# Graph convolution, then tensor-product edge messages, with row normalisation

A Trainium2 kernel in raw Bass, and a series of changes to it. Each change is traced through the code, then its result is given.

The Pool engine gathers source rows by indirect DMA into two buffers `xg[k]`, first from `y_d` for layer 0 and then from `x1_d` for layer 1. The vector engine builds one-hot destination matrices, and the tensor engine multiplies the rows by them to form sums in PSUM, which the vector engine adds into `sumT`. In layer 1 the tensor engine also makes the edge weights in `ps_bank`, the scalar engine applies the ReLU and copies scalar features, and the vector engine forms products and messages chunk by chunk. `sums_to_rows` turns finished groups of sums into node rows in `ps_rows`, which `fetch_rows` reads for normalisation. Named semaphores order every hand-over, including reuse of PSUM banks, and `all_near` selects between an unrolled near path and a looped far path.

## The inputs

The reference program's inputs, by name, type and shape:

~~~text
x: float32 [12500, 32]
src: int32 [212500]
dst: int32 [212500]
edge_attr_32: float32 [212500, 32]
edge_attr_4: float32 [212500, 4]
L1_gnn_W1: float32 [32, 64]
L1_gnn_b1: float32 [64]
L1_gnn_W2: float32 [64, 256]
L1_gnn_b2: float32 [256]
L1_gnn_si_w0: float32 [8, 8]
L1_gnn_si_w1: float32 [8, 8]
~~~

## The kernel

This version passes the check below. Parts that the changes do not touch are left out, as marked.

~~~python
import math
from contextlib import ExitStack
import concourse.bass as bass
from concourse import mybir
F32 = mybir.dt.float32
BF16 = mybir.dt.bfloat16
F16 = mybir.dt.float16
I32 = mybir.dt.int32
ALU = mybir.AluOpType
ACT = mybir.ActivationFunctionType
AX_X = mybir.AxisListType.X
RMAX = bass.bass_isa.ReduceOp.max
P = 128
TPG = 4
GPC = 4
TPC = TPG * GPC
SPC = 2
TPS = TPC // SPC
SW = 76
TWIN = 11
UT = 11
QUARTERS = 4
QUARTER = TPC // QUARTERS
UPP = 8
DVE_TILES = (5,)
CPP = 5
UW = 104
D3 = 96
RANGES = 3
HR = 33
HB = 14
KR = 5
OHS = P + 2
LR = 15
GB = 14
SLACK = 40
WIDE = 512
D = 32
MUL = 8
HID = 64
WN = 4 * MUL * MUL
DM = 8 * MUL
ALPHA = 0.25
C110 = 1.0 / 3.0 ** 0.5
SI_SCALE = 1.0 / MUL ** 0.5
EPS = 1e-5
def gnn_program(nc, x_d, src_d, dst_d, first_d, efT_d, sh_d, w1_d, b1_d, w2_d, si_d, out_d):
    n_out = out_d.shape[0]
    NPAD = x_d.shape[0]
    NP = NPAD // P
    CHUNKS = src_d.shape[0]
    TILES = CHUNKS * TPC
    GROUPS = CHUNKS * GPC
    WIDES = -(-(n_out + SW) // WIDE)
    SUMW = WIDES * WIDE
    NC = P
    SKIPS = -(-NP * D // WIDE)
    PAIRS = CHUNKS // 2
    PT = CPP * TPC + UPP * UT
    PATTERNS = -(-TILES // PT)
    U = PATTERNS * UPP
    DT = U * UT
    CG = (TILES - DT) // TPC
    LAST = TILES - UPP * UT
    REGULAR = (PATTERNS - 1) * PT
    RW = HR * TWIN
    LW = -(-RANGES * RW // 4) * 4
    RISE = n_out / CHUNKS
    NG = NP // GB
    HBS = NP // HB
    SPLITS = 2
    SC = NP // SPLITS
    SHARES = UT - 1
    HPC = GPC // 2
# ... lines 75 to 77 left out
    def dve_evicts(i):
        return len(DVE_TILES) * (i // UT) + sum(t < i % UT for t in DVE_TILES)
    def act_evicts(i):
        return i - dve_evicts(i)
    def chunk_tile(n):
        return n // CPP * PT + n % CPP * TPC
    def unit_tile(u):
        return (u // UPP * PT + CPP * TPC if u < U - UPP else LAST) + u % UPP * UT
    SRC_LOADS = sum(1 + (unit_tile(n * UPP) % TPC != 0) + ((unit_tile(n * UPP) + UPP * UT) % TPC != 0)
                    for n in range(PATTERNS))
    def chunk_turn(n):
        return U * (n + 1) // CG
    def chunks_of(u):
        return [n for n in range(CG) if chunk_turn(n) == u]
    def last_chunk_of(g):
        return CHUNKS - 1 if g == NG - 1 else min(CHUNKS - 1, math.ceil((GB * P * (g + 1) + SLACK) / RISE) - 1)
    def turn_of(g):
        tiles = TPC * (last_chunk_of(g) + 1)
        unit = max(u for u in range(U) if unit_tile(u) < tiles)
        chunk = max(n for n in range(CG) if chunk_tile(n) < tiles)
        return max(unit + 2, chunk_turn(chunk) + 1)
    def pace_slots():
        per_chunk = U * UT / CG
        slots = []
        for m in range(QUARTERS * (CG - 2)):
            u, t = divmod(int(per_chunk * (m / QUARTERS + 1)) + 2, UT)
            slots.append((u, min(max(t, 1), UT - 2)))
        return slots
    paced = pace_slots()
    assert len(set(paced)) == len(paced) and all(1 <= u <= U for u, _ in paced)
    groups_at = {turn_of(g): g for g in range(NG)}
    assert len(groups_at) == NG
    def tile_of(slot):
        return slot // 2 + slot % 2 * TPS
    def slot_of(tile):
        return tile % TPS * 2 + tile // TPS
    def counted_tiles(row):
        return (row[:, 0:REGULAR].rearrange("p (n q) -> p n q", q=PT)[:, :, CPP * TPC:PT], row[:, LAST:TILES])
    def counted_places(t):
        return t[:, 0:DT - UPP * UT].rearrange("p (n q) -> p n q", q=UPP * UT), t[:, DT - UPP * UT:DT]
    ctx = ExitStack()
    with ctx:
        def sb(name, shape, dt=F32):
            return ctx.enter_context(nc.sbuf_tensor(name, shape, dt))
        def sem(name):
            return ctx.enter_context(nc.semaphore(name))
        y_d = nc.dram_tensor("scaled_x_table", (NPAD, D), F32).ap()
        x1_d = nc.dram_tensor("x1_table", (NPAD, D), F32).ap()
        x_sb = sb("x_sb", [P, NP, D])
        CW = HR * RANGES * P // 2
# ... lines 128 to 233 left out
        ps = ctx.enter_context(nc.psum_tensor("ps", [P, 8, 512], F32))
# ... lines 235 to 284 left out
        s_place = sem("s_place")
        s_placed = sem("s_placed")
        s_far = sem("s_far")
        s_high_part = sem("s_high_part")
        s_mid_part = sem("s_mid_part")
        s_mlane = sem("s_mlane")
        s_shp = sem("s_shp")
        s_low_part = sem("s_low_part")
        s_rest = sem("s_rest")
        s_ohlow = sem("s_ohlow")
        s_spread = sem("s_spread")
        s_count = sem("s_count")
        s_evict = sem("s_evict")
        s_evict_d = sem("s_evict_d")
        s_apply = sem("s_apply")
        s_dense = sem("s_dense")
        s_dacc = sem("s_dacc")
        s_blank = sem("s_blank")
        s_ohs = sem("s_ohs")
        s_pace = sem("s_pace")
        s_turned = sem("s_turned")
        s_turnedc = sem("s_turnedc")
        s_piece = sem("s_piece")
        s_pick = sem("s_pick")
        s_xrow = sem("s_xrow")
        s_edge = [sem(f"s_edge{k}") for k in range(2)]
# ... lines 311 to 340 left out
        def blocks_of(t, g):
            return t[:, g * GB:(g + 1) * GB, :]
        x_flat = x_sb[:].rearrange("p h f -> p (h f)")
        def skip_pieces(q):
            return [(c, min(P, NP * D - c)) for c in range(q * WIDE, min(NP * D, (q + 1) * WIDE), P)]
# ... lines 346 to 348 left out
        def _(sp):
# ... lines 350 to 356 left out
            sp.dma_start(unit_first[:, 0:U - UPP].rearrange("o (n v) -> o n v", v=UPP),
                         first_row[0][:, :, 0::UT],
                         allow_slow_non_contiguous=True).then_inc(s_din, 16)
            sp.dma_start(unit_first[:, U - UPP:U], first_row[1][:, 0::UT],
                         allow_slow_non_contiguous=True).then_inc(s_din, 16)
            for n in range(PATTERNS):
                to = dsrc[:, n * UPP * UT:(n + 1) * UPP * UT]
# ... lines 364 to 436 left out
        def _(pool):
# ... lines 438 to 475 left out
            def gather(layer, k, i, rows, table):
                loads = SPC if layer == 0 else 1
                pool.wait_ge(s_idx[layer][k], 16 * loads * i + 16 * loads)
                if not isinstance(i, int) or i:
                    if layer == 0:
                        pool.wait_ge(s_sum[0], 2 * i + k - 1)
                    else:
                        pool.wait_ge(s_ft, 2 * (2 * i + k - 1))
                        pool.wait_ge(s_scal, 2 * (2 * i + k - 1))
                elif layer == 0:
                    pool.wait_ge(s_table[0], 16 * SPLITS)
                else:
                    pool.wait_ge(s_sum[0], CG)
                    pool.wait_ge(s_table[1], 16 * NG)
                pool.sem_inc(s_begun[layer], 1)
                for t in range(TPC):
                    if layer == 0 and t % QUARTER == 0 and (not isinstance(i, int) or i):
                        pool.wait_ge(s_pace, QUARTERS * (2 * i + k - 2) + t // QUARTER + 1)
                        pool.sem_inc(s_begun[0], 1)
                    tile = t if layer == 0 else tile_of(t)
                    pool.indirect_dma_start(
                        rows[k][:, t, :], None, table,
                        bass.IndirectOffsetOnAxis(ap=idx[k][:, tile:tile + 1], axis=0),
                    ).then_inc(s_g[layer][k], 16)
            for layer, rows, source, pairs in ((0, xg, y_d, CG // 2), (1, xg, x1_d, PAIRS)):
                for k in range(2):
                    gather(layer, k, 0, rows, source)
                with pool.Fori(1, pairs) as i:
                    for k in range(2):
                        gather(layer, k, i, rows, source)
                if layer == 0:
                    gather(0, 0, CG // 2, rows, source)
        @block.scalar
        def _(act):
            def clear_sums(layer):
                act.activation(sumT[layer], zero_b[0:sumT[layer].shape[0], 0:1].to_broadcast([sumT[layer].shape[0], SUMW]),
                               ACT.Copy).then_inc(s_zero, 1)
            act.wait_ge(s_bounds, 2)
            for v, places_of in enumerate((rel_tile, rel_b[:])):
# ... lines 515 to 527 left out
            act.wait_ge(s_scaled, SPLITS)
            act.activation(table[:, :, 0:D], blocks, ACT.Copy).then_inc(s_high_part, 1)
            def middle_part():
                act.wait_ge(s_rest, 1)
                act.activation(table[:, :, D:2 * D], blocks, ACT.Copy).then_inc(s_mid_part, 1)
            def evict(u, t):
                i = u * UT + t
# ... lines 535 to 540 left out
                act.activation(counts[u % 2][:, :, t * TWIN:(t + 1) * TWIN].rearrange("p (r h) w -> p r h w", r=RANGES),
                               ps_ring[i % 2].rearrange("p r (h w) -> p r h w", w=TWIN),
                               ACT.Copy).then_inc(s_evict, 1)
            def take_rows(u):
                act.wait_ge(s_apply, u + 1)
                if u >= 1:
                    act.wait_ge(s_placed, u)
                    act.wait_ge(s_dsb, u)
                act.activation(rows_u[:], ps_dense, ACT.Copy).then_inc(s_dsb, 1)
            def deviations(layer, g):
                cut = slice(g * GB, (g + 1) * GB)
                act.wait_ge(s_var[layer], g + 1)
                act.activation(std[:, cut], var[:, cut], ACT.Sqrt, bias=eps[:], scale=1.0 / D).then_inc(s_std[layer], 1)
            def all_deviations(layer):
                act.wait_ge(s_last[layer], 1)
                act.wait_ge(s_std[layer], NG - 1)
                act.activation(std[:], var[:], ACT.Sqrt, bias=eps[:], scale=1.0 / D).then_inc(s_std[layer], 1)
# ... lines 558 to 568 left out
            all_deviations(0)
            act.wait_ge(s_tr[0], NG)
            clear_sums(1)
            for q in range(SKIPS):
                parts_of = skip_pieces(q)
                act.wait_ge(s_xt, q + 1)
                act.activation(x1T[q % 2][0:parts_of[-1][1], 0:P * len(parts_of)], ps_xt[0:parts_of[-1][1], 0:P * len(parts_of)],
                               ACT.Copy).then_inc(s_xtc, 1)
                act.wait_ge(s_si, q + 1)
                if q == 0:
                    act.wait_ge(s_table[1], 16 * NG)
                a, b = parts_of[0][0], sum(parts_of[-1])
                act.activation(x_flat[:, a:b], ps_si[:, 0:b - a], ACT.Copy).then_inc(s_sic, 1)
            def rectify(q):
                act.wait_ge(s_h, q + 1)
                if q >= 2:
                    act.wait_ge(s_w, 2 * (q - 1))
                act.activation(hT[q % 2][:], ps_h2, ACT.Relu, bias=b1[:]).then_inc(s_relu, 1)
            def scalars(n):
                k = n % 2
                act.wait_ge(s_g[1][k], 16 * TPC * (n // 2 + 1))
                if n >= 2:
                    act.wait_ge(s_prod, 2 * GPC * (n - 1))
                act.activation(feat[k][:, :, 0::2, :], xg[k][:, :, 0:MUL].unsqueeze(2).to_broadcast([P, TPC, 2, MUL]),
                               ACT.Copy).then_inc(s_scal, 1)
                act.activation(vec[k][:].rearrange("p t m i -> p t i m"),
                               xg[k][:, :, MUL:D].rearrange("p t (i m) -> p t i m", m=3), ACT.Copy).then_inc(s_scal, 1)
            act.wait_ge(s_win, 128)
            act.wait_ge(s_w2x, 11)
            act.wait_ge(s_b2, 9)
            late = {n + 3: g for n, g in rows_at.items()}
            for n in range(CHUNKS):
                rectify(HPC * n)
                scalars(n)
                rectify(HPC * n + 1)
                if n in late:
                    deviations(1, late[n])
            all_deviations(1)
        @block.tensor
        def _(pe):
            ohhi_v = ohhi[:, 0:NP * TPC].rearrange("p (c t) -> p c t", t=TPC)
            ohlo_v = ohlo[:, 0:NC * TPC].rearrange("p (c t) -> p c t", t=TPC)
# ... lines 611 to 613 left out
            for n in range(CHUNKS):
# ... lines 615 to 619 left out
                if n % 4 == 3:
                    mm.then_inc(s_tmm, 1)
            pe.wait_ge(s_near, 1)
            all_near = pe.value_load(near[0:1, 0:1], min_val=0, max_val=1)
            pe.matmul(ps_deg, zero_b[:], zero_b[:, 0:NP], start=True, stop=False)
            with pe.If(all_near == 1):
                for i in range(TWIN):
                    a, b = ((ohhi_v, ohlo_v), (ohhi_w, ohlo_w))[i % 2]
                    pe.wait_ge(s_ndoh, 3 * i + 10)
                    for t in range(TPC):
                        mm = pe.matmul(ps_deg, b[0:CHUNKS, :, t], a[0:CHUNKS, :, t], start=False, stop=False)
                    mm.then_inc(s_ndmm, 1)
            with pe.Else():
                with pe.Fori(0, PAIRS) as i:
                    for k, (a, b) in enumerate(((ohhi_v, ohlo_v), (ohhi_w, ohlo_w))):
                        pe.wait_ge(s_doh, 4 * i + 2 * k + 6)
                        for t in range(TPC):
                            mm = pe.matmul(ps_deg, b[:, :, t], a[:, :, t], start=False, stop=False)
                        mm.then_inc(s_dmm, 1)
            pe.matmul(ps_deg, zero_b[:], zero_b[:, 0:NP], start=False, stop=True).then_inc(s_degree, 1)
            pe.wait_ge(s_maxdeg, 1)
            pe.wait_ge(s_tile_at, 2)
            pe.transpose(ps_pos, node_at, ident[0:U, 0:U]).then_inc(s_tile_at, 1)
            chunks_in, units_in, groups_out = [0], [0], [0]
            def wait_sums_bank():
                if chunks_in[0]:
                    pe.wait_ge(s_acc[0], SPC * chunks_in[0])
                if units_in[0]:
                    pe.wait_ge(s_dacc, units_in[0])
                if groups_out[0]:
                    pe.wait_ge(s_ld[0], groups_out[0])
            def window_sums(n):
                k = n % 2
                pe.wait_ge(s_g[0][k], 16 * TPC * (n // 2 + 1))
                pe.wait_ge(s_oh[0], n + 1)
                wait_sums_bank()
                chunks_in[0] += 1
                for t in range(TPC):
                    mm = pe.matmul(ps_sum[0][:, t // TPS, :], xg[k][:, t, :], oh[0][k][:, t, :],
                                   start=(t % TPS == 0), stop=(t % TPS == TPS - 1))
                mm.then_inc(s_sum[0], 1)
            def message_sums(n, tiles=range(TPS)):
                k = n % 2
                if tiles[0] == 0:
                    pe.wait_ge(s_msg, 2 * n + 2)
                    pe.wait_ge(s_oh[1], n + 1)
                    if n >= 1:
                        pe.wait_ge(s_acc[1], SPC * n)
                for t in tiles:
                    mm = pe.matmul(ps_pair, msg[k][:, SPC * t:SPC * (t + 1), :].rearrange("p s f -> p (s f)"), oh[1][k][:, t::TPS, :],
                                   start=(t == 0), stop=(t == TPS - 1))
                if tiles[-1] == TPS - 1:
                    mm.then_inc(s_sum[1], 1)
            def wide_sums(layer, rows, n, landed):
                HALVES = TPC // 2
                with pe.Fori(0, WIDES) as v:
                    if layer == 0:
                        pe.wait_ge(*landed)
                    else:
                        pe.wait_ge(s_msg, 2 * n + 2)
                    for m in range(HALVES):
                        pe.wait_ge(s_woh[layer], n * (WIDES * HALVES) + v * HALVES + m + 1)
                        for t in range(2):
                            row = 2 * m + t if layer == 0 else slot_of(2 * m + t)
                            mm = pe.matmul(ps_wide[layer], rows[:, row, :], wide_oh[layer][:, t, :],
                                           start=(m == 0 and t == 0), stop=(m == HALVES - 1 and t == 1))
                        mm.then_inc(s_wmm[layer], 1)
                pe.wait_ge(s_wmm[layer], (n + 1) * (WIDES * HALVES) + 1)
                pe.sem_inc(s_sum[layer], 1)
            def sums_to_rows(layer, g, gathered, dense, blocks=range(GB)):
                if blocks[0] == 0:
                    pe.wait_ge(s_acc[layer], SPC * gathered)
                    if layer == 0:
                        pe.wait_ge(s_dacc, dense)
                        groups_out[0] += 1
                    if g >= 1:
                        pe.wait_ge(s_ld[layer], g)
                for b in blocks:
                    col = (g * GB + b) * P
                    mm = pe.matmul(ps_rows[layer][:, b * D:(b + 1) * D], sumT[layer][:, col:col + P],
                                   parts[0:D3, :] if layer == 0 else places[:], start=True, stop=True)
                if blocks[-1] == GB - 1:
                    mm.then_inc(s_tr[layer], 1)
            def count_tile(i):
                pe.wait_ge(s_spread, i + 1)
                if i >= 2:
                    if (i - 2) % UT in DVE_TILES:
                        pe.wait_ge(s_evict_d, dve_evicts(i - 1))
                    else:
                        pe.wait_ge(s_evict, act_evicts(i - 1))
                for r in range(RANGES):
                    mm = pe.matmul(ps_ring[i % 2][:, r, :], ohlow[:, i % LR, 0:P], spread[i % KR][:, r * RW:(r + 1) * RW],
                                   start=True, stop=True)
                mm.then_inc(s_count, 1)
            def apply_counts(u, share):
                if share == 0:
# ... lines 716 to 721 left out
                    if u >= 1:
                        pe.wait_ge(s_dsb, u)
                for h in range(NP * share // SHARES, NP * (share + 1) // SHARES):
                    mm = pe.matmul(ps_dense, counts[u % 2][:, h, :], table[:, h, :], start=(h == 0), stop=(h == NP - 1))
                if share == SHARES - 1:
                    mm.then_inc(s_apply, 1)
                elif (u + 1, share + 1) in paced:
                    mm.then_inc(s_pace, 1)
            def place_unit(u):
                pe.wait_ge(s_dsb, u + 1)
                pe.wait_ge(s_place, u + 1)
                wait_sums_bank()
                units_in[0] += 1
                pe.matmul(ps_unit, rows_u[:], place_u[:], start=True, stop=True).then_inc(s_placed, 1)
            def turn(u):
                for t in range(UT):
# ... lines 738 to 748 left out
            def pick_rows(tile):
                pe.wait_ge(s_ohs, tile * 2 + 3)
                pe.matmul(ps_low, ohlow[:, 0, 0:P], ident_b[:], start=True, stop=True).then_inc(s_turned, 1)
                pe.wait_ge(s_turnedc, tile + 1)
                for j in range(HBS):
                    if j >= 4:
                        pe.wait_ge(s_pick, tile * (2 * HBS) + 2 * (j - 4) + 1)
                    for v in range(3):
                        mm = pe.matmul(ps_piece[j], ohlowT, table[:, j * HB:(j + 1) * HB, v * D:(v + 1) * D],
                                       start=(v == 0), stop=(v == 2))
                    mm.then_inc(s_piece, 1)
            with pe.If(all_near == 1):
                pe.wait_ge(s_pos, 1)
                for u in range(U + 2):
                    turn(u)
            with pe.Else():
                pe.wait_ge(s_key, 7)
                pe.wait_ge(s_pos, 1)
                for b in range(7):
                    for c in range(WIDE // P):
                        mm = pe.matmul(ps[:, b, c * P:(c + 1) * P], zero_b[:], zero_b[:], start=True, stop=True)
                mm.then_inc(s_blank, 1)
                pe.wait_ge(s_blank, 1)
                pe.sem_inc(s_apply, U)
                pe.sem_inc(s_placed, U)
                pe.sem_inc(s_count, DT)
                pe.sem_inc(s_pace, QUARTERS * (CG - 2))
                pe.wait_ge(s_evict, act_evicts(DT))
                pe.wait_ge(s_dsb, U)
                for k in range(2):
                    wide_sums(0, xg[k], k, (s_g[0][k], 16 * TPC))
                with pe.Fori(1, CG // 2) as i:
                    for k in range(2):
# ... lines 782 to 793 left out
            for q in range(SKIPS):
                if q >= 1:
                    pe.wait_ge(s_xtc, q)
                for b, (c, w) in enumerate(skip_pieces(q)):
                    mm = pe.transpose(ps_xt[0:w, b * P:(b + 1) * P], x_flat[:, c:c + w], ident[:])
                mm.then_inc(s_xt, 1)
                pe.wait_ge(s_xtc, q + 1)
                if q >= 1:
                    pe.wait_ge(s_sic, q)
                for b, (c, w) in enumerate(skip_pieces(q)):
                    mm = pe.matmul(ps_si[:, b * P:b * P + w], x1T[q % 2][0:w, b * P:(b + 1) * P], si[0:w, 0:w],
                                   start=True, stop=True)
                mm.then_inc(s_si, 1)
            pe.wait_ge(s_sic, SKIPS)
            def hidden_pair(n, k, m, edges, first):
                if m == 0:
                    pe.wait_ge(s_edge[k], edges)
                if not first:
                    pe.wait_ge(s_relu, HPC * n + m)
                pe.matmul(ps_h2, w1[:, 2 * m:2 * m + 2, :].rearrange("p g h -> p (g h)"), efT[k][:],
                          start=True, stop=True).then_inc(s_h, 1)
            def weights(n, j, first=False):
                if not first:
                    pe.wait_ge(s_prod, 2 * (GPC * n + j - 1))
                for v in range(2):
                    pe.matmul(ps_bank[j % 2][v], ones_b[:],
                              b2p[:].rearrange("p h f -> p (h f)"), start=True, stop=False)
                pe.wait_ge(s_relu, HPC * n + j // 2 + 1)
                for v in range(2):
                    t = j % 2 * 2 + v
                    mm = pe.matmul(ps_bank[j % 2][v], hT[j // 2][:, t * P:(t + 1) * P],
                                   w2t[:].rearrange("p h c o i -> p (h c o i)"), start=False, stop=True)
                mm.then_inc(s_w, 1)
            def message_rows(n):
                return msg[n % 2]
            def chunk(n, k, edges, at, sums, pieces=1):
                hidden_pair(n, k, 0, edges, at == 0)
                weights(n, 0, at == 0)
                weights(n, 1, at == 0)
                hidden_pair(n, k, 1, edges, False)
                if at and pieces == 2:
                    sums(n - 1, range(0, TPS // 2))
                weights(n, 2)
                weights(n, 3)
                if at and pieces == 2:
                    sums(n - 1, range(TPS // 2, TPS))
                elif at:
                    sums(n - 1)
            with pe.If(all_near == 1):
                for n in range(CHUNKS):
                    chunk(n, n % 2, 32 * (n // 2) + 32, n,
                          message_sums, 2)
                    if n in rows_at:
                        sums_to_rows(1, rows_at[n], n - 1, 0, range(0, GB // 2))
                    if n - 1 in rows_at:
                        sums_to_rows(1, rows_at[n - 1], n - 2, 0, range(GB // 2, GB))
                message_sums(CHUNKS - 1)
                sums_to_rows(1, NG - 1, CHUNKS, 0)
            with pe.Else():
                for k in range(2):
                    chunk(k, k, 32, k, lambda m: wide_sums(1, message_rows(m), m, None))
                with pe.Fori(1, PAIRS) as i:
                    for k in range(2):
                        chunk(2 * i + k, k, 32 * i + 32, 2, lambda m: wide_sums(1, msg[1 - k], m, None))
                wide_sums(1, message_rows(CHUNKS - 1), CHUNKS - 1, None)
                for g in range(NG):
                    sums_to_rows(1, g, CHUNKS, 0)
        @block.vector
        def _(dve):
            steps = [0]
            def step(ins):
# ... lines 865 to 870 left out
            dve.tensor_tensor(rel_b[:].rearrange("p (m t) -> p m t", t=TPS), dst_i[:].rearrange("p (m t) -> p m t", t=TPS),
                              first_of.to_broadcast([P, CHUNKS * SPC, TPS]), ALU.subtract).then_inc(s_rel, 1)
            dve.wait_ge(s_pool_c, 1)
            step(dve.tensor_copy(lane_f[:], lane_i[:]))
# ... lines 875 to 913 left out
            dve.tensor_tensor(node_at[:, 0:UT * TWIN].rearrange("u (t w) -> u t w", w=TWIN),
                              tile_at.unsqueeze(2).to_broadcast([U, UT, TWIN]),
                              lane_f[0:U, 0:TWIN].unsqueeze(1).to_broadcast([U, UT, TWIN]), ALU.add).then_inc(s_tile_at, 1)
            dve.wait_ge(s_span, 1)
            step(dve.tensor_reduce(near_f[:, 0:1], spans[:], AX_X, ALU.max))
# ... lines 919 to 925 left out
            def halves(t, k):
                return t[:, 2048 * k:2048 * (k + 1)].rearrange("p (c t) -> p c t", t=TPC)
# ... lines 928 to 987 left out
            for q in range(SPLITS):
                c = slice(q * SC, (q + 1) * SC)
                dve.tensor_tensor(blocks[:, c, :], x_sb[:, c, :],
                                  dinv[:, c].unsqueeze(2).to_broadcast([P, SC, D]), ALU.mult).then_inc(s_scaled, 1)
            dve.memset(var[:], 1.0).then_inc(s_key, 1)
            dve.wait_ge(s_src, 16 * SRC_LOADS)
# ... lines 994 to 1024 left out
            for v in range(3):
                dve.wait_ge(s_b2, 3 * v + 2)
                part = slice(32 * v, 32 * v + 1)
                dve.tensor_copy(b2p[part], b2f[part].unsqueeze(1).to_broadcast([1, 2, WN])).then_inc(s_b2, 1)
                if v < 2:
                    dve.tensor_copy(b2h, b2f).then_inc(s_b2, 1)
                    dve.wait_ge(s_b2, 3 * v + 4)
                    dve.tensor_tensor(b2f, b2f, b2h, ALU.subtract).then_inc(s_b2, 1)
            def tiles(t, first, count):
                if isinstance(first, int):
                    return t[:, first:first + count]
                return t[:, bass.ds(first, count)]
            def one_hots(layer, n):
                k = n % 2
                if n >= 2:
                    dve.wait_ge(s_sum[layer], n - 1)
                a = chunk_tile(n) if layer == 0 else n * TPC
                spans_of = near_lanes[:, 0:SW] if layer == 0 else ps_mlane
                dve.tensor_tensor(oh[layer][k], rel_b[:, a:a + TPC].unsqueeze(2).to_broadcast([P, TPC, SW]),
                                  spans_of.unsqueeze(1).to_broadcast([P, TPC, SW]),
                                  ALU.is_equal).then_inc(s_oh[layer], 1)
            def load_bases(tile):
                at = tile // TPG
                _, found = nc.values_load_multi_w_load_instructions(
                    first_i[0:1, at:at + GPC], engines=[mybir.EngineType.DVE], min_val=0, max_val=n_out,
                    skip_runtime_bounds_check_because="the first edges of spans point to nodes 0 to n_out, the padding's")
                return found[::GPC // SPC]
            def add_sums(n, bases):
                dve.wait_ge(s_sum[1], n + 1)
                if n:
                    dve.wait_ge(s_acc[1], SPC * n)
                for v in range(SPC):
                    at = bass.ds(bases[v], SW)
                    part = slice(v * DM, (v + 1) * DM)
                    dve.tensor_tensor(sumT_all[part, at], sumT_all[part, at], ps_pair[part, v, :],
                                      ALU.add).then_inc(s_acc[1], 1)
            def add_wide_sums(layer, n, reduced=None, of=None):
                HALVES = TPC // 2
                dsts, first = (dst_f, n * TPC) if of is None else of
                chain = (1 + 2 * WIDES) * n
                if layer == 1:
                    dve.wait_ge(s_red, reduced)
                dve.wait_ge(s_wadd[layer], chain)
                dve.tensor_copy(wide_lane, lane_f[:]).then_inc(s_wadd[layer], 1)
                with dve.Fori(0, WIDES) as v:
                    dve.wait_ge(s_wadd[layer], chain + 2 * v + 1)
                    for m in range(HALVES):
                        made = n * (WIDES * HALVES) + v * HALVES + m
                        dve.wait_ge(s_wmm[layer], made + 1)
                        dve.tensor_tensor(wide_oh[layer], tiles(dsts, first + 2 * m, 2).unsqueeze(2).to_broadcast([P, 2, WIDE]),
                                          wide_lane.unsqueeze(1).to_broadcast([P, 2, WIDE]),
                                          ALU.is_equal).then_inc(s_woh[layer], 1)
                    dve.wait_ge(s_woh[layer], made + 1)
                    dve.tensor_scalar(wide_lane, wide_lane, float(WIDE), None,
                                      ALU.add).then_inc(s_wadd[layer], 1)
                    dve.wait_ge(s_wmm[layer], made + 2)
                    at = bass.ds(v * WIDE, WIDE)
                    dve.tensor_tensor(sumT_all[0:(D, DM)[layer], at], sumT_all[0:(D, DM)[layer], at], ps_wide[layer], ALU.add).then_inc(s_wadd[layer], 1)
                dve.wait_ge(s_wadd[layer], chain + 2 * WIDES + 1)
                dve.sem_inc(s_acc[layer], SPC)
# ... lines 1085 to 1089 left out
            def spread_over(t, g):
                return t[:, g * GB:(g + 1) * GB].unsqueeze(2).to_broadcast([P, GB, D])
            def fetch_rows(layer, g, z):
                dve.wait_ge(s_tr[layer], g + 1)
                rows = ps_rows[layer].rearrange("p (h f) -> p h f", f=D)
                if layer == 0:
                    dve.tensor_tensor(z, rows, spread_over(dinv, g), ALU.mult).then_inc(s_ld[0], 1)
                    dve.wait_ge(s_ld[0], g + 1)
                    dve.wait_ge(s_node[0], link(0, dve.tensor_tensor(z, z, blocks_of(x_sb, g), ALU.add)))
                else:
                    dve.wait_ge(s_sic, SKIPS)
                    dve.tensor_tensor(z, rows, blocks_of(x_sb, g), ALU.add).then_inc(s_ld[1], 1)
# ... lines 1102 to 1112 left out
            def variance(layer, g):
                dve.wait_ge(s_node[layer], links[layer])
                return dve.tensor_reduce(var[:, g * GB:(g + 1) * GB], z_sq[:], AX_X, ALU.add)
            def centre(layer, g, z):
                mean_of(layer, g, z)
                less_mean(layer, g, z)
                squares(layer, z)
                return variance(layer, g)
# ... lines 1121 to 1131 left out
            def normalise(layer, buffer):
                links[layer] = 0
                dve.wait_ge(s_std[layer], NG - 1)
                for g in range(NG):
                    fetch_rows(layer, g, blocks_of(buffer, g))
                    last = centre(layer, g, blocks_of(buffer, g))
                    dve.wait_ge(s_node[layer], link(layer, last))
                dve.sem_inc(s_last[layer], 1)
                for g in range(NG):
                    scale(layer, g, blocks_of(buffer, g), NG)
# ... lines 1142 to 1193 left out
            def clear_pads(k):
                dve.memset(counts[k][:, :, UT * TWIN:P], 0.0).then_inc(s_pads, 1)
# ... lines 1196 to 1222 left out
            with dve.If(all_near == 1):
                for u in range(U + 2):
                    for t in range(UT):
# ... lines 1226 to 1254 left out
                        if t == 9 and u in groups_at:
                            g = groups_at[u]
                            fetch_rows(0, g, z_row[:])
                            centre(0, g, z_row[:]).then_inc(s_last[0] if g == NG - 1 else s_var[0], 1)
                scale(0, NG - 1, z_row[:], NG)
            with dve.Else():
# ... lines 1261 to 1282 left out
                    add_wide_sums(0, m + CG, of=(dst_c, m * TPC))
                dve.sem_inc(s_dacc, U)
                normalise(0, z_sb)
            dve.wait_ge(s_zero, 2)
            dve.tensor_copy(ps_mlane, lane_f[:, 0:SW]).then_inc(s_mlane, 1)
            dve.wait_ge(s_mlane, 1)
            def harmonics(n, k, edges):
                dve.wait_ge(s_edge[k], edges)
                dve.tensor_copy(ps_sh[k].rearrange("p (t q) m -> p t q m", q=SPC),
                                sh[k][:].rearrange("p (q t) m -> p t q m", q=SPC)).then_inc(s_shp, 1)
            def features(n, k, landed, first):
                dve.wait_ge(s_g[1][k], landed)
                dve.wait_ge(s_shp, n + 1)
                if not first:
                    dve.wait_ge(s_prod, 2 * GPC * n)
                    dve.wait_ge(s_ft, 2 * n)
                dve.tensor_tensor(dots[:], xg[k][:, :, MUL:D].rearrange("p t (i m) -> p t i m", m=3),
                                  ps_sh[k][:, :, 1:4].unsqueeze(2).to_broadcast([P, TPC, MUL, 3]),
                                  ALU.mult).then_inc(s_ft, 1)
                dve.wait_ge(s_ft, 2 * n + 1)
                dve.tensor_reduce(feat[k][:, :, 1, :], dots[:], AX_X, ALU.add).then_inc(s_ft, 1)
            def products(n, k, j, first):
                g = GPC * n + j
# ... lines 1306 to 1310 left out
                dve.tensor_tensor(
# ... lines 1312 to 1314 left out
                    .to_broadcast([P, TPG, 3, MUL, MUL]),
                    ALU.mult).then_inc(s_prod, 1)
                dve.tensor_tensor(
                    prod[b][:, :, 3:6],
                    ps_w[b][:, :, 3 * MUL * MUL:].rearrange("p t (o i) -> p t o i", o=MUL).unsqueeze(2)
                    .to_broadcast([P, TPG, 3, MUL, MUL]),
                    vec[k][:, cut].unsqueeze(3).to_broadcast([P, TPG, 3, MUL, MUL]),
                    ALU.mult).then_inc(s_prod, 1)
            def reduce_products(n, k, j):
                g = GPC * n + j
                dve.wait_ge(s_prod, 2 * g + 2)
                dve.tensor_reduce(
                    msg[k][:, TPG * j:TPG * (j + 1), 2 * MUL:DM],
                    prod[j % 2].rearrange("p t c o i -> p t (c o) i"),
                    AX_X, ALU.add).then_inc(s_red, 1)
            def messages(n, k):
                dve.wait_ge(s_red, GPC * n + GPC)
                dve.tensor_tensor(msg[k][:, :, 4 * MUL:DM], msg[k][:, :, 4 * MUL:DM],
                                  ps_sh[k][:, :, 0:1].to_broadcast([P, TPC, 4 * MUL]), ALU.mult).then_inc(s_msg, 1)
                dve.tensor_tensor(msg[k][:, :, 0:3 * MUL].rearrange("p t (m o) -> p t m o", m=3),
                                  msg[k][:, :, 2 * MUL:3 * MUL].unsqueeze(2).to_broadcast([P, TPC, 3, MUL]),
                                  ps_sh[k][:, :, 1:4].unsqueeze(3).to_broadcast([P, TPC, 3, MUL]),
                                  ALU.mult).then_inc(s_msg, 1)
            def edge_chunk(n, k, edges, landed, at, near_sums, centred=None, ready=None):
                first = at == 0
                harmonics(n, k, edges)
                features(n, k, landed, first)
                dve.wait_ge(s_ft, 2 * n + 2)
                dve.wait_ge(s_scal, 2 * n + 2)
                if at >= 2:
                    dve.wait_ge(s_sum[1], n - 1)
                if near_sums and at >= 1:
                    bases = load_bases(TPC * (n - 1))
                for j in range(GPC):
                    products(n, k, j, first and j < 2)
                    if near_sums and j == 0:
                        one_hots(1, n)
                    if j >= 1:
                        reduce_products(n, k, j - 1)
                    if not near_sums and j == 1 and at >= 1:
                        add_wide_sums(1, n - 1, GPC * n + 1)
                    if centred is not None:
                        z = blocks_of(z_sb, centred)
                        if j == 1:
                            fetch_rows(1, centred, z)
                        if j == 2:
                            mean_of(1, centred, z)
                        if j == 3:
                            less_mean(1, centred, z)
                    if ready is not None and j == 1:
                        inverse(1, ready, ready + 1)
                    if ready is not None and j == 2:
                        scaled(1, ready, blocks_of(z_sb, ready))
                    if near_sums and j == 3 and at >= 1:
                        add_sums(n - 1, bases)
                reduce_products(n, k, GPC - 1)
                if centred is not None:
                    squares(1, z)
                messages(n, k)
                if centred is not None:
                    variance(1, centred).then_inc(s_var[1], 1)
            with dve.If(all_near == 1):
                for n in range(CHUNKS):
                    edge_chunk(n, n % 2, 32 * (n // 2) + 32, 16 * TPC * (n // 2 + 1), n, True, rows_at.get(n - 2), rows_at.get(n - 4))
                add_sums(CHUNKS - 1, load_bases(TPC * (CHUNKS - 1)))
                fetch_rows(1, NG - 1, blocks_of(z_sb, NG - 1))
                centre(1, NG - 1, blocks_of(z_sb, NG - 1)).then_inc(s_last[1], 1)
                scale(1, NG - 1, blocks_of(z_sb, NG - 1), NG)
            with dve.Else():
                dve.sem_inc(s_var[1], NG - 1)
                for k in range(2):
                    edge_chunk(k, k, 32, 16 * TPC, k, False)
                with dve.Fori(1, PAIRS) as i:
                    for k in range(2):
                        edge_chunk(2 * i + k, k, 32 * i + 32, 16 * TPC * i + 16 * TPC, 2, False)
                add_wide_sums(1, CHUNKS - 1, GPC * CHUNKS)
                normalise(1, z_sb)
def kernel(**inputs):
    import numpy as np
    import concourse.bacc as bacc
    from concourse.bass_utils import run_bass_kernel_spmd
    x, src, dst = (np.asarray(inputs[n]) for n in ("x", "src", "dst"))
    ef, sh = np.asarray(inputs["edge_attr_32"]), np.asarray(inputs["edge_attr_4"])
    w1, b1 = np.asarray(inputs["L1_gnn_W1"]), np.asarray(inputs["L1_gnn_b1"])
    w2, b2 = np.asarray(inputs["L1_gnn_W2"]), np.asarray(inputs["L1_gnn_b2"])
    si0, si1 = np.asarray(inputs["L1_gnn_si_w0"]), np.asarray(inputs["L1_gnn_si_w1"])
    n, e = x.shape[0], src.shape[0]
    chunks = -(-e // (P * TPC))
    chunks += chunks % 2
    ep = chunks * P * TPC
    rows = -(-(n + 1) // P) * P
    def padded(a, count, value=0):
        out = np.full((count, *a.shape[1:]), value, a.dtype)
        out[:a.shape[0]] = a
        return out
    dst_p = padded(dst, ep, n)
    w1_g = np.zeros((P, GPC, HID), w1.dtype)
    for g in range(GPC):
        w1_g[D * g:D * (g + 1), g, :] = w1
    w2_p = np.zeros((P, WN), w2.dtype)
    for to, of in enumerate((0, 1, 3, 2)):
        w2_p[0:HID, 64 * to:64 * to + 64] = w2[:, 64 * of:64 * of + 64]
        w2_p[HID, 64 * to:64 * to + 64] = b2[64 * of:64 * of + 64]
    si_p = np.zeros((P, P), si0.dtype)
    for g in range(P // D):
        si_p[D * g:D * g + MUL, D * g:D * g + MUL] = si0
        for m in range(3):
            si_p[D * g + MUL + m:D * (g + 1):3, D * g + MUL + m:D * (g + 1):3] = si1
    arrays = {
        "x": padded(x, rows),
        "src": np.ascontiguousarray(padded(src, ep).reshape(chunks, TPC, P).transpose(0, 2, 1)),
        "dst": np.ascontiguousarray(dst_p.reshape(chunks * TPC, P).T),
        "first": np.ascontiguousarray(dst_p[::TPG * P].reshape(1, -1)),
        "efT": np.ascontiguousarray(padded(ef, ep).reshape(chunks, GPC, TPG * P, D).transpose(0, 1, 3, 2)
                                    .reshape(chunks, GPC * D, TPG * P)),
        "sh": np.ascontiguousarray(padded(sh, ep).reshape(chunks, TPC, P, 4).transpose(0, 2, 1, 3)),
        "w1": w1_g,
        "b1": np.ascontiguousarray(b1.reshape(-1, 1)),
        "w2": w2_p,
        "si": si_p,
    }
    nc = bacc.Bacc("TRN2", target_bir_lowering=False, num_devices=1)
    args = [nc.dram_tensor(f"in_{name}", a.shape, mybir.dt.from_np(a.dtype), kind="ExternalInput").ap()
            for name, a in arrays.items()]
    out = nc.dram_tensor("out_rows", (n, D), F32, kind="ExternalOutput").ap()
    gnn_program(nc, *args, out)
    r = run_bass_kernel_spmd(nc, [{f"in_{name}": a for name, a in arrays.items()}], core_ids=[0])
    return r.results[0]["out_rows"]
~~~

## The check

Each version is built for the chip and then run in the instruction-level simulator with its race detector on. The run must end, and the outputs must be finite and agree with the reference within bounds. A version can fail by a data race (a PSUM bank conflict among them), a semaphore race, a deadlock, NaN or inf, wrong values, a read of memory that it has not written, or a refusal by the build. The simulator fills memory that was never written with NaN and refuses most reads of bytes that still belong to an earlier tile.

## Change 1, to the kernel above

~~~diff
--- before.py
+++ after.py
@@ -19,8 +19,6 @@
 SW = 76
 TWIN = 11
 UT = 11
-QUARTERS = 4
-QUARTER = TPC // QUARTERS
 UPP = 8
 DVE_TILES = (5,)
 CPP = 5
@@ -96,15 +94,6 @@
         unit = max(u for u in range(U) if unit_tile(u) < tiles)
         chunk = max(n for n in range(CG) if chunk_tile(n) < tiles)
         return max(unit + 2, chunk_turn(chunk) + 1)
-    def pace_slots():
-        per_chunk = U * UT / CG
-        slots = []
-        for m in range(QUARTERS * (CG - 2)):
-            u, t = divmod(int(per_chunk * (m / QUARTERS + 1)) + 2, UT)
-            slots.append((u, min(max(t, 1), UT - 2)))
-        return slots
-    paced = pace_slots()
-    assert len(set(paced)) == len(paced) and all(1 <= u <= U for u, _ in paced)
     groups_at = {turn_of(g): g for g in range(NG)}
     assert len(groups_at) == NG
     def tile_of(slot):
@@ -301,7 +290,6 @@
         s_dacc = sem("s_dacc")
         s_blank = sem("s_blank")
         s_ohs = sem("s_ohs")
-        s_pace = sem("s_pace")
         s_turned = sem("s_turned")
         s_turnedc = sem("s_turnedc")
         s_piece = sem("s_piece")
@@ -489,9 +477,6 @@
                     pool.wait_ge(s_table[1], 16 * NG)
                 pool.sem_inc(s_begun[layer], 1)
                 for t in range(TPC):
-                    if layer == 0 and t % QUARTER == 0 and (not isinstance(i, int) or i):
-                        pool.wait_ge(s_pace, QUARTERS * (2 * i + k - 2) + t // QUARTER + 1)
-                        pool.sem_inc(s_begun[0], 1)
                     tile = t if layer == 0 else tile_of(t)
                     pool.indirect_dma_start(
                         rows[k][:, t, :], None, table,
@@ -593,13 +578,24 @@
                                ACT.Copy).then_inc(s_scal, 1)
                 act.activation(vec[k][:].rearrange("p t m i -> p t i m"),
                                xg[k][:, :, MUL:D].rearrange("p t (i m) -> p t i m", m=3), ACT.Copy).then_inc(s_scal, 1)
+            def harmonics(n):
+                k = n % 2
+                act.wait_ge(s_edge[k], 32 * (n // 2) + 32)
+                if n >= 2:
+                    act.wait_ge(s_msg, 2 * (n - 1))
+                act.activation(ps_sh[k].rearrange("p (t q) m -> p t q m", q=SPC),
+                               sh[k][:].rearrange("p (q t) m -> p t q m", q=SPC), ACT.Copy).then_inc(s_shp, 1)
             act.wait_ge(s_win, 128)
             act.wait_ge(s_w2x, 11)
             act.wait_ge(s_b2, 9)
+            act.wait_ge(s_mlane, 1)
+            harmonics(0)
             late = {n + 3: g for n, g in rows_at.items()}
             for n in range(CHUNKS):
                 rectify(HPC * n)
                 scalars(n)
+                if n + 1 < CHUNKS:
+                    harmonics(n + 1)
                 rectify(HPC * n + 1)
                 if n in late:
                     deviations(1, late[n])
@@ -725,8 +721,6 @@
                     mm = pe.matmul(ps_dense, counts[u % 2][:, h, :], table[:, h, :], start=(h == 0), stop=(h == NP - 1))
                 if share == SHARES - 1:
                     mm.then_inc(s_apply, 1)
-                elif (u + 1, share + 1) in paced:
-                    mm.then_inc(s_pace, 1)
             def place_unit(u):
                 pe.wait_ge(s_dsb, u + 1)
                 pe.wait_ge(s_place, u + 1)
@@ -772,7 +766,6 @@
                 pe.sem_inc(s_apply, U)
                 pe.sem_inc(s_placed, U)
                 pe.sem_inc(s_count, DT)
-                pe.sem_inc(s_pace, QUARTERS * (CG - 2))
                 pe.wait_ge(s_evict, act_evicts(DT))
                 pe.wait_ge(s_dsb, U)
                 for k in range(2):
@@ -1040,6 +1033,8 @@
                     dve.wait_ge(s_sum[layer], n - 1)
                 a = chunk_tile(n) if layer == 0 else n * TPC
                 spans_of = near_lanes[:, 0:SW] if layer == 0 else ps_mlane
+                if layer == 1:
+                    dve.wait_ge(s_shp, n + 1)
                 dve.tensor_tensor(oh[layer][k], rel_b[:, a:a + TPC].unsqueeze(2).to_broadcast([P, TPC, SW]),
                                   spans_of.unsqueeze(1).to_broadcast([P, TPC, SW]),
                                   ALU.is_equal).then_inc(s_oh[layer], 1)
@@ -1286,10 +1281,6 @@
             dve.wait_ge(s_zero, 2)
             dve.tensor_copy(ps_mlane, lane_f[:, 0:SW]).then_inc(s_mlane, 1)
             dve.wait_ge(s_mlane, 1)
-            def harmonics(n, k, edges):
-                dve.wait_ge(s_edge[k], edges)
-                dve.tensor_copy(ps_sh[k].rearrange("p (t q) m -> p t q m", q=SPC),
-                                sh[k][:].rearrange("p (q t) m -> p t q m", q=SPC)).then_inc(s_shp, 1)
             def features(n, k, landed, first):
                 dve.wait_ge(s_g[1][k], landed)
                 dve.wait_ge(s_shp, n + 1)
@@ -1335,9 +1326,8 @@
                                   msg[k][:, :, 2 * MUL:3 * MUL].unsqueeze(2).to_broadcast([P, TPC, 3, MUL]),
                                   ps_sh[k][:, :, 1:4].unsqueeze(3).to_broadcast([P, TPC, 3, MUL]),
                                   ALU.mult).then_inc(s_msg, 1)
-            def edge_chunk(n, k, edges, landed, at, near_sums, centred=None, ready=None):
+            def edge_chunk(n, k, landed, at, near_sums, centred=None, ready=None):
                 first = at == 0
-                harmonics(n, k, edges)
                 features(n, k, landed, first)
                 dve.wait_ge(s_ft, 2 * n + 2)
                 dve.wait_ge(s_scal, 2 * n + 2)
@@ -1375,7 +1365,7 @@
                     variance(1, centred).then_inc(s_var[1], 1)
             with dve.If(all_near == 1):
                 for n in range(CHUNKS):
-                    edge_chunk(n, n % 2, 32 * (n // 2) + 32, 16 * TPC * (n // 2 + 1), n, True, rows_at.get(n - 2), rows_at.get(n - 4))
+                    edge_chunk(n, n % 2, 16 * TPC * (n // 2 + 1), n, True, rows_at.get(n - 2), rows_at.get(n - 4))
                 add_sums(CHUNKS - 1, load_bases(TPC * (CHUNKS - 1)))
                 fetch_rows(1, NG - 1, blocks_of(z_sb, NG - 1))
                 centre(1, NG - 1, blocks_of(z_sb, NG - 1)).then_inc(s_last[1], 1)
@@ -1383,10 +1373,10 @@
             with dve.Else():
                 dve.sem_inc(s_var[1], NG - 1)
                 for k in range(2):
-                    edge_chunk(k, k, 32, 16 * TPC, k, False)
+                    edge_chunk(k, k, 16 * TPC, k, False)
                 with dve.Fori(1, PAIRS) as i:
                     for k in range(2):
-                        edge_chunk(2 * i + k, k, 32 * i + 32, 16 * TPC * i + 16 * TPC, 2, False)
+                        edge_chunk(2 * i + k, k, 16 * TPC * i + 16 * TPC, 2, False)
                 add_wide_sums(1, CHUNKS - 1, GPC * CHUNKS)
                 normalise(1, z_sb)
 def kernel(**inputs):
~~~

The change removes the s_pace pacing of layer-0 gathers, and moves the ps_sh copy from the vector engine to a scalar-engine harmonics that runs one chunk ahead, first waiting for s_mlane. Two things are to be checked: whether every harmonics write to ps_sh[k] is ordered against vector-engine accesses it must not overlap, and whether gather needs only its remaining waits and s_begun[0] counts to reuse xg[k] safely.

`ps` has eight banks of 512 fp32 columns. In layer 1 the four `ps_bank[j % 2][v]` outputs and `ps_h2` fill five. `ps_rows[1]` (448 columns) and `ps_pair` (152) need one each: together they exceed 512, and the tensor engine writes them while the vector engine uses `ps_sh` and `ps_mlane`. One bank is left for `ps_mlane` (76) and both `ps_sh` buffers (64 each).

`act.wait_ge(s_mlane, 1)` puts the `ps_mlane` copy before `harmonics(0)`. Then `rectify(0)` waits on `s_h`, `scalars(0)` on `s_g[1][0]`, and `harmonics(1)` only on `s_edge[1]`, since `n >= 2` is false. Meanwhile `features(0)`, released by `s_shp` at 1, reads `ps_sh[0]` into `dots`. Up to `harmonics(1)` the scalar engine waits on nothing that follows this read, so its write of `ps_sh[1]` can meet it. The Trainium skill's page "PSUM — Partial Sum Buffer" states that two engines collide in one bank and quadrant even at different addresses.

In `gather`, `pool.wait_ge(s_sum[0], 2 * i + k - 1)` covers `window_sums(2 * i + k - 2)`, the previous reader of `xg[k]`. The race is in the `ps_sh` bank.

Verdict: it fails with a data race.

Result: the version failed with a data race.

~~~text
PsumBankConflict: PSUM bank conflict (core 0): Activation WRITE(ps) and the earlier DVE READ(ps) both use PSUM bank 5, partitions 0-31, and nothing orders them: the earlier instruction is DVE instruction #2333 and engine Activation is only synchronized with DVE instructions through #2332. Two engines may not access one 2048-byte PSUM bank within the same 32-partition quadrant at the same time, reads included and whether or not their bytes overlap (here partitions 0-127 on DVE and 0-127 on Activation): the bank is one single-ported RAM per partition and the hardware does not arbitrate. On trn2 the NEFF runs to completion and NRT reports TRAINIUM_NC_ERROR_TYPE_PSUM_COLLISION (NRT_EXEC_COMPLETED_WITH_ERR, code 1004), a colliding read can return corrupted data and a colliding Activation or DVE write is mostly dropped; measured for every pairing of a PE write, an Activation read or write and a DVE read or write in one block, clean across quadrants and across banks. Order the two with a semaphore wait, or put them on different banks. (neuron-cc's scheduler fences such pairs, in a pass concourse does not run; Tile serializes the accesses to each PSUM bank.)
[cut]
~~~

## Change 2, to the kernel above

~~~diff
--- before.py
+++ after.py
@@ -19,8 +19,6 @@
 SW = 76
 TWIN = 11
 UT = 11
-QUARTERS = 4
-QUARTER = TPC // QUARTERS
 UPP = 8
 DVE_TILES = (5,)
 CPP = 5
@@ -96,15 +94,6 @@
         unit = max(u for u in range(U) if unit_tile(u) < tiles)
         chunk = max(n for n in range(CG) if chunk_tile(n) < tiles)
         return max(unit + 2, chunk_turn(chunk) + 1)
-    def pace_slots():
-        per_chunk = U * UT / CG
-        slots = []
-        for m in range(QUARTERS * (CG - 2)):
-            u, t = divmod(int(per_chunk * (m / QUARTERS + 1)) + 2, UT)
-            slots.append((u, min(max(t, 1), UT - 2)))
-        return slots
-    paced = pace_slots()
-    assert len(set(paced)) == len(paced) and all(1 <= u <= U for u, _ in paced)
     groups_at = {turn_of(g): g for g in range(NG)}
     assert len(groups_at) == NG
     def tile_of(slot):
@@ -301,7 +290,6 @@
         s_dacc = sem("s_dacc")
         s_blank = sem("s_blank")
         s_ohs = sem("s_ohs")
-        s_pace = sem("s_pace")
         s_turned = sem("s_turned")
         s_turnedc = sem("s_turnedc")
         s_piece = sem("s_piece")
@@ -489,9 +477,6 @@
                     pool.wait_ge(s_table[1], 16 * NG)
                 pool.sem_inc(s_begun[layer], 1)
                 for t in range(TPC):
-                    if layer == 0 and t % QUARTER == 0 and (not isinstance(i, int) or i):
-                        pool.wait_ge(s_pace, QUARTERS * (2 * i + k - 2) + t // QUARTER + 1)
-                        pool.sem_inc(s_begun[0], 1)
                     tile = t if layer == 0 else tile_of(t)
                     pool.indirect_dma_start(
                         rows[k][:, t, :], None, table,
@@ -593,6 +578,13 @@
                                ACT.Copy).then_inc(s_scal, 1)
                 act.activation(vec[k][:].rearrange("p t m i -> p t i m"),
                                xg[k][:, :, MUL:D].rearrange("p t (i m) -> p t i m", m=3), ACT.Copy).then_inc(s_scal, 1)
+            def harmonics(n):
+                k = n % 2
+                act.wait_ge(s_edge[k], 32 * (n // 2) + 32)
+                if n >= 2:
+                    act.wait_ge(s_msg, 2 * (n - 1))
+                act.activation(ps_sh[k].rearrange("p (t q) m -> p t q m", q=SPC),
+                               sh[k][:].rearrange("p (q t) m -> p t q m", q=SPC), ACT.Copy).then_inc(s_shp, 1)
             act.wait_ge(s_win, 128)
             act.wait_ge(s_w2x, 11)
             act.wait_ge(s_b2, 9)
@@ -600,6 +592,8 @@
             for n in range(CHUNKS):
                 rectify(HPC * n)
                 scalars(n)
+                if n + 1 < CHUNKS:
+                    harmonics(n + 1)
                 rectify(HPC * n + 1)
                 if n in late:
                     deviations(1, late[n])
@@ -725,8 +719,6 @@
                     mm = pe.matmul(ps_dense, counts[u % 2][:, h, :], table[:, h, :], start=(h == 0), stop=(h == NP - 1))
                 if share == SHARES - 1:
                     mm.then_inc(s_apply, 1)
-                elif (u + 1, share + 1) in paced:
-                    mm.then_inc(s_pace, 1)
             def place_unit(u):
                 pe.wait_ge(s_dsb, u + 1)
                 pe.wait_ge(s_place, u + 1)
@@ -772,7 +764,6 @@
                 pe.sem_inc(s_apply, U)
                 pe.sem_inc(s_placed, U)
                 pe.sem_inc(s_count, DT)
-                pe.sem_inc(s_pace, QUARTERS * (CG - 2))
                 pe.wait_ge(s_evict, act_evicts(DT))
                 pe.wait_ge(s_dsb, U)
                 for k in range(2):
@@ -1040,6 +1031,8 @@
                     dve.wait_ge(s_sum[layer], n - 1)
                 a = chunk_tile(n) if layer == 0 else n * TPC
                 spans_of = near_lanes[:, 0:SW] if layer == 0 else ps_mlane
+                if layer == 1:
+                    dve.wait_ge(s_shp, n + 1)
                 dve.tensor_tensor(oh[layer][k], rel_b[:, a:a + TPC].unsqueeze(2).to_broadcast([P, TPC, SW]),
                                   spans_of.unsqueeze(1).to_broadcast([P, TPC, SW]),
                                   ALU.is_equal).then_inc(s_oh[layer], 1)
@@ -1286,10 +1279,6 @@
             dve.wait_ge(s_zero, 2)
             dve.tensor_copy(ps_mlane, lane_f[:, 0:SW]).then_inc(s_mlane, 1)
             dve.wait_ge(s_mlane, 1)
-            def harmonics(n, k, edges):
-                dve.wait_ge(s_edge[k], edges)
-                dve.tensor_copy(ps_sh[k].rearrange("p (t q) m -> p t q m", q=SPC),
-                                sh[k][:].rearrange("p (q t) m -> p t q m", q=SPC)).then_inc(s_shp, 1)
             def features(n, k, landed, first):
                 dve.wait_ge(s_g[1][k], landed)
                 dve.wait_ge(s_shp, n + 1)
@@ -1335,9 +1324,8 @@
                                   msg[k][:, :, 2 * MUL:3 * MUL].unsqueeze(2).to_broadcast([P, TPC, 3, MUL]),
                                   ps_sh[k][:, :, 1:4].unsqueeze(3).to_broadcast([P, TPC, 3, MUL]),
                                   ALU.mult).then_inc(s_msg, 1)
-            def edge_chunk(n, k, edges, landed, at, near_sums, centred=None, ready=None):
+            def edge_chunk(n, k, landed, at, near_sums, centred=None, ready=None):
                 first = at == 0
-                harmonics(n, k, edges)
                 features(n, k, landed, first)
                 dve.wait_ge(s_ft, 2 * n + 2)
                 dve.wait_ge(s_scal, 2 * n + 2)
@@ -1375,7 +1363,7 @@
                     variance(1, centred).then_inc(s_var[1], 1)
             with dve.If(all_near == 1):
                 for n in range(CHUNKS):
-                    edge_chunk(n, n % 2, 32 * (n // 2) + 32, 16 * TPC * (n // 2 + 1), n, True, rows_at.get(n - 2), rows_at.get(n - 4))
+                    edge_chunk(n, n % 2, 16 * TPC * (n // 2 + 1), n, True, rows_at.get(n - 2), rows_at.get(n - 4))
                 add_sums(CHUNKS - 1, load_bases(TPC * (CHUNKS - 1)))
                 fetch_rows(1, NG - 1, blocks_of(z_sb, NG - 1))
                 centre(1, NG - 1, blocks_of(z_sb, NG - 1)).then_inc(s_last[1], 1)
@@ -1383,10 +1371,10 @@
             with dve.Else():
                 dve.sem_inc(s_var[1], NG - 1)
                 for k in range(2):
-                    edge_chunk(k, k, 32, 16 * TPC, k, False)
+                    edge_chunk(k, k, 16 * TPC, k, False)
                 with dve.Fori(1, PAIRS) as i:
                     for k in range(2):
-                        edge_chunk(2 * i + k, k, 32 * i + 32, 16 * TPC * i + 16 * TPC, 2, False)
+                        edge_chunk(2 * i + k, k, 16 * TPC * i + 16 * TPC, 2, False)
                 add_wide_sums(1, CHUNKS - 1, GPC * CHUNKS)
                 normalise(1, z_sb)
 def kernel(**inputs):
~~~

The change removes the s_pace pacing of layer-0 gathers and moves the ps_sh copy from the vector engine to a scalar-engine harmonics called inside the chunk loop with n + 1. Two things are to be checked: whether the scalar-engine writes to ps_sh are ordered against vector-engine accesses around ps_mlane and messages, and whether every chunk's ps_sh[k] is filled and s_shp reaches the n + 1 that features awaits.

`ps` has eight banks. The four `ps_bank[j % 2][v]` outputs and `ps_h2` fill five with 512 fp32 columns each. `ps_rows[1]` and `ps_pair`, which the tensor engine writes while the vector engine uses `ps_sh` and `ps_mlane`, need one each (448 + 152 exceeds 512). `ps_mlane` and both `ps_sh` buffers share the last one.

The vector engine copies into `ps_mlane` after `dve.wait_ge(s_zero, 2)`, which the scalar engine's own `clear_sums(1)` releases. The scalar engine goes on: `rectify(0)` waits on `s_h`, `scalars(0)` on `s_g[1][0]`, `harmonics(1)` on `s_edge[1]`, and `s_msg` is skipped while `n` is 1. The scalar engine does not wait on `s_mlane`. The copy and the write of `ps_sh[1]` are therefore unordered in one bank, a race. Later writes wait for `messages(n - 2)`.

The calls fill chunks 1 to `CHUNKS - 1`, so `s_shp` ends at `CHUNKS - 1`. `features(0)` passes on chunk 1's increment and reads a `ps_sh[0]` that no `harmonics` filled; `features(CHUNKS - 1)` waits for ever. The race comes first, since `features(0)` waits for that very write.

Verdict: it fails with a data race.

Result: the version failed with a data race.

~~~text
PsumBankConflict: PSUM bank conflict (core 0): Activation WRITE(ps) and the earlier DVE WRITE(ps) both use PSUM bank 5, partitions 0-31, and nothing orders them: the earlier instruction is DVE instruction #2332 and engine Activation is only synchronized with DVE instructions through #2331. Two engines may not access one 2048-byte PSUM bank within the same 32-partition quadrant at the same time, reads included and whether or not their bytes overlap (here partitions 0-127 on DVE and 0-127 on Activation): the bank is one single-ported RAM per partition and the hardware does not arbitrate. On trn2 the NEFF runs to completion and NRT reports TRAINIUM_NC_ERROR_TYPE_PSUM_COLLISION (NRT_EXEC_COMPLETED_WITH_ERR, code 1004), a colliding read can return corrupted data and a colliding Activation or DVE write is mostly dropped; measured for every pairing of a PE write, an Activation read or write and a DVE read or write in one block, clean across quadrants and across banks. Order the two with a semaphore wait, or put them on different banks. (neuron-cc's scheduler fences such pairs, in a pass concourse does not run; Tile serializes the accesses to each PSUM bank.)
[cut]
~~~

## Change 3, to the kernel above

~~~diff
--- before.py
+++ after.py
@@ -288,6 +288,7 @@
         s_high_part = sem("s_high_part")
         s_mid_part = sem("s_mid_part")
         s_mlane = sem("s_mlane")
+        s_tail = [sem(f"s_tail{j}") for j in range(GPC)]
         s_shp = sem("s_shp")
         s_low_part = sem("s_low_part")
         s_rest = sem("s_rest")
@@ -496,15 +497,18 @@
                     pool.indirect_dma_start(
                         rows[k][:, t, :], None, table,
                         bass.IndirectOffsetOnAxis(ap=idx[k][:, tile:tile + 1], axis=0),
-                    ).then_inc(s_g[layer][k], 16)
+                    ).then_inc(s_tail[t // TPG] if layer == 1 and k and isinstance(i, int) and i else s_g[layer][k], 16)
             for layer, rows, source, pairs in ((0, xg, y_d, CG // 2), (1, xg, x1_d, PAIRS)):
                 for k in range(2):
                     gather(layer, k, 0, rows, source)
-                with pool.Fori(1, pairs) as i:
+                with pool.Fori(1, pairs - layer) as i:
                     for k in range(2):
                         gather(layer, k, i, rows, source)
                 if layer == 0:
                     gather(0, 0, CG // 2, rows, source)
+                else:
+                    for k in range(2):
+                        gather(1, k, PAIRS - 1, rows, source)
         @block.scalar
         def _(act):
             def clear_sums(layer):
@@ -593,14 +597,29 @@
                                ACT.Copy).then_inc(s_scal, 1)
                 act.activation(vec[k][:].rearrange("p t m i -> p t i m"),
                                xg[k][:, :, MUL:D].rearrange("p t (i m) -> p t i m", m=3), ACT.Copy).then_inc(s_scal, 1)
+            def scalars_by_groups(n):
+                k = n % 2
+                act.wait_ge(s_prod, 2 * GPC * (n - 1))
+                for j in range(GPC):
+                    cut = slice(TPG * j, TPG * (j + 1))
+                    act.wait_ge(s_tail[j], 16 * TPG)
+                    act.activation(feat[k][:, cut, 0::2, :],
+                                   xg[k][:, cut, 0:MUL].unsqueeze(2).to_broadcast([P, TPG, 2, MUL]),
+                                   ACT.Copy).then_inc(s_scal, 1)
+                    act.activation(vec[k][:, cut].rearrange("p t m i -> p t i m"),
+                                   xg[k][:, cut, MUL:D].rearrange("p t (i m) -> p t i m", m=3),
+                                   ACT.Copy).then_inc(s_scal, 1)
             act.wait_ge(s_win, 128)
             act.wait_ge(s_w2x, 11)
             act.wait_ge(s_b2, 9)
             late = {n + 3: g for n, g in rows_at.items()}
             for n in range(CHUNKS):
                 rectify(HPC * n)
-                scalars(n)
+                if n < CHUNKS - 1:
+                    scalars(n)
                 rectify(HPC * n + 1)
+                if n == CHUNKS - 1:
+                    scalars_by_groups(n)
                 if n in late:
                     deviations(1, late[n])
             all_deviations(1)
@@ -660,8 +679,11 @@
                 mm.then_inc(s_sum[0], 1)
             def message_sums(n, tiles=range(TPS)):
                 k = n % 2
+                if n == CHUNKS - 1:
+                    pe.wait_ge(s_msg, 2 * n + tiles[-1] + 1)
                 if tiles[0] == 0:
-                    pe.wait_ge(s_msg, 2 * n + 2)
+                    if n < CHUNKS - 1:
+                        pe.wait_ge(s_msg, 2 * n + 2)
                     pe.wait_ge(s_oh[1], n + 1)
                     if n >= 1:
                         pe.wait_ge(s_acc[1], SPC * n)
@@ -847,7 +869,8 @@
                         sums_to_rows(1, rows_at[n], n - 1, 0, range(0, GB // 2))
                     if n - 1 in rows_at:
                         sums_to_rows(1, rows_at[n - 1], n - 2, 0, range(GB // 2, GB))
-                message_sums(CHUNKS - 1)
+                for j in range(GPC):
+                    message_sums(CHUNKS - 1, range(2 * j, 2 * j + 2))
                 sums_to_rows(1, NG - 1, CHUNKS, 0)
             with pe.Else():
                 for k in range(2):
@@ -855,6 +878,7 @@
                 with pe.Fori(1, PAIRS) as i:
                     for k in range(2):
                         chunk(2 * i + k, k, 32 * i + 32, 2, lambda m: wide_sums(1, msg[1 - k], m, None))
+                pe.wait_ge(s_msg, 2 * CHUNKS + 2 * GPC - 2)
                 wide_sums(1, message_rows(CHUNKS - 1), CHUNKS - 1, None)
                 for g in range(NG):
                     sums_to_rows(1, g, CHUNKS, 0)
~~~

The change signals the last chunk's layer-1 gathers on four s_tail semaphores, splits its scalar-engine copies by tile group, and issues its message_sums in four pieces with separate s_msg waits. Two things are to be checked: whether s_g[1][k] reaches the count that features awaits for the last chunk, and whether s_msg reaches each count that the tensor engine awaits for that chunk.

`CHUNKS` is even, so the last chunk, n = `CHUNKS - 1`, has k = 1, and `features` waits there for `s_g[1][1]` at 16 * TPC * PAIRS = 256 * PAIRS. `gather` with i = 0 gives 256, and `pool.Fori(1, pairs - layer)` gives 256 on each of PAIRS - 2 trips. `gather(1, k, PAIRS - 1, rows, source)` passes a nonzero int, so for k = 1 its sixteen DMAs increment `s_tail`. `s_g[1][1]` ends at 256 * (PAIRS - 1).

The vector engine stops in `features`, before this chunk's `products`. On the tensor engine `weights(n, 2)` waits for `s_prod` at 2 * (GPC * n + 1), which needs `products` for n and j = 0. The scalar engine finishes `scalars_by_groups` and stops in `all_deviations(1)` on `s_last[1]`, a vector-engine increment. Pool has no gather left, so nothing raises `s_g[1][1]` again: a deadlock.

`messages` adds two per chunk, so `s_msg` can total 2n + 2. The four `message_sums` pieces wait for 2n + 2, 2n + 4, 2n + 6 and 2n + 8, and three are out of reach. This second fault lies behind `weights(n, 2)`, where the tensor engine already stands.

Verdict: it deadlocks.

Result: the version deadlocked.

~~~text
DeadlockException: Deadlock detected!
simulate(): machine quiescent with 40 timeline(s) still parked — deadlock:
  core 0 I-24050: parked on DeviceAcquire { device: Engine { engine: PE, component: WAIT_STAGE }, role: OTHER, parts: DeviceParts { mask: 65535, mode: 0 } }
  core 0 I-24050: parked on SemWait { wait: SyncWait { sync_type: semaphore, id: 210, ant_name: Some("s_prod"), wait_mode: sem_ge_imm, wait_value: Some(826), wait_reg: None }, receive_overhead_ns: 29 }
  core 0 I-24051: parked on DeviceAcquire { device: Engine { engine: PE, component: WAIT_STAGE }, role: OTHER, parts: DeviceParts { mask: 65535, mode: 0 } }
  core 0 I-24053: parked on DeviceAcquire { device: Engine { engine: PE, component: WAIT_STAGE }, role: OTHER, parts: DeviceParts { mask: 65535, mode: 0 } }
[cut]
~~~
